# A change to a kernel

A Trainium2 kernel in raw Bass. Each change is traced through the code before it is run; then its result is given, and at the end why.

## The inputs

From the reference program:

~~~python
kernel_name = 'mk_adj_resnorm_d2_adj_r2_6a0649'
~~~

The reference program's inputs, by name, type and shape:

~~~text
x: float32 [2048, 256]
adj: float32 [2048, 2048]
L1_gnn_W_sa: float32 [256, 256]
L1_gnn_a_sa: float32 [1, 512]
L1_gnn_W_gcnb: float32 [256, 256]
L1_gnn_b_gcnb: float32 [256]
L1_gnn_Wa: float32 [1, 512]
L1_gnn_ba: float32 [1]
L1_gnn_Wb: float32 [1, 512]
L1_gnn_bb: float32 [1]
~~~

## The kernel

This version passes the check below.

~~~python
import concourse.bass as bass
from concourse import mybir
from contextlib import ExitStack
P = 128
def two_layer_gnn(nc, x, adj, adj_t, w_cat, a_sa, bias_row, out):
    F32, F32R, I8 = mybir.dt.float32, mybir.dt.float32r, mybir.dt.int8
    ALU, ACT, AX = mybir.AluOpType, mybir.ActivationFunctionType, mybir.AxisListType
    N, D = x.shape
    NB = N // P
    NQ = 4
    QT = NB // NQ
    QC = QT * P
    HALF = N // 2
    KT = D // P
    HC = D + 4
    GC = D + 2
    WC = HC + GC
    LN_EPS, COUNT_EPS, SUM_EPS, SLOPE = 1e-5, 1e-24, 1e-5, 0.01
    ctx = ExitStack()
    with ctx:
        def sb(name, shape, dt, stack=None):
            return (stack or ctx).enter_context(nc.sbuf_tensor(name, shape, dt))
        def bank(name):
            return ctx.enter_context(nc.psum_tensor(name, [P, 512], F32))
        def sem(name):
            return ctx.enter_context(nc.semaphore(name))
        h_hi, h_lo = sb("h_hi", [P, NB, D], F32R), sb("h_lo", [P, NB, D], F32R)
        g_hi, g_lo = sb("g_hi", [P, NB, GC], F32R), sb("g_lo", [P, NB, GC], F32R)
        x1 = sb("x1", [P, NB, D], F32)
        right = sb("right", [P, N], F32)
        blk_hi, blk_lo = sb("blk_hi", [P, NB, P], F32R), sb("blk_lo", [P, NB, P], F32R)
        rows = sb("rows", [P, 2, N], F32)
        cols = sb("cols", [P, 2, N], F32)
        w_f = sb("w_f", [P, KT, WC], F32)
        w_hi, w_lo = sb("w_hi", [P, KT, WC], F32R), sb("w_lo", [P, KT, WC], F32R)
        vr = sb("vr", [P, KT], F32)
        vr_hi, vr_lo = sb("vr_hi", [P, KT, P], F32R), sb("vr_lo", [P, KT, P], F32R)
        xt_hi, xt_lo = sb("xt_hi", [P, KT, P], F32R), sb("xt_lo", [P, KT, P], F32R)
        brow = sb("brow", [P, GC], F32)
        brow_hi, brow_lo = sb("brow_hi", [P, GC], F32R), sb("brow_lo", [P, GC], F32R)
        first_row = sb("first_row", [P, P], F32R)
        ident = sb("ident", [P, P], F32)
        nodecols = sb("nodecols", [P, NB, 3], F32)
        left99, left01 = sb("left99", [P, NB], F32), sb("left01", [P, NB], F32)
        minus_half = sb("minus_half", [P, 1], F32)
        cnt = sb("cnt", [P, 1], F32)
        cnt_g = sb("cnt_g", [P, 1], F32)
        scale = sb("scale", [P, 1], F32)
        deg2 = sb("deg2", [P, 2], F32)
        deg = sb("deg", [P, 1], F32)
        rdeg = sb("rdeg", [P, 2], F32)
        stats, mv = sb("stats", [P, 6], F32), sb("mv", [P, 2], F32)
        var_g, rstd = sb("var_g", [P, 1], F32), sb("rstd", [P, 1], F32)
        y = sb("y", [P, D], F32)
        x1_now = sb("x1_now", [P, D], F32)
        one = ExitStack()
        a_bc = sb("a_bc", [P, 2 * D], F32)
        x_hi, x_lo = sb("x_hi", [P, NB, D], F32R, one), sb("x_lo", [P, NB, D], F32R, one)
        inc = sb("inc", [P, N], F32, one)
        sgn, pos = sb("sgn", [P, N], I8, one), sb("pos", [P, N], I8, one)
        one.close()
        ct_hi, ct_lo = sb("ct_hi", [P, NB, P], F32R), sb("ct_lo", [P, NB, P], F32R)
        e = sb("e", [P, 2, N], F32)
        right01 = sb("right01", [P, N], F32)
        rowsum4 = sb("rowsum4", [P, 2, NQ], F32)
        rowsum, rrow = sb("rowsum", [P, 1], F32), sb("rrow", [P, 1], F32)
        zl, tl, attn = sb("zl", [P, 2], F32), sb("tl", [P, 2], F32), sb("attn", [P, 2], F32)
        coef = sb("coef", [P, 1], F32)
        nb_part = sb("nb_part", [P, D], F32)
        z, th, sig = sb("z", [P, D], F32), sb("th", [P, D], F32), sb("sig", [P, D], F32)
        out_sb = sb("out_sb", [P, 2, D], F32)
        turned = [bank("turned0"), bank("turned1")]
        acc = [bank("acc0"), bank("acc1")]
        ps_x, ps_h, ps_g, ps_r = bank("ps_x"), bank("ps_h"), bank("ps_g"), bank("ps_r")
        rows_in = sem("rows_in")
        rows2_in = sem("rows2_in")
        cols_in = sem("cols_in")
        x_in = [sem(f"x_in{q}") for q in range(NQ)]
        w_in, a_in, b_in = sem("w_in"), sem("a_in"), sem("b_in")
        id0, id1, ones0, ones1 = sem("id0"), sem("id1"), sem("ones0"), sem("ones1")
        half_set, brow0 = sem("half_set"), sem("brow0")
        xhi_done, xlo_done = sem("xhi_done"), sem("xlo_done")
        sgn_done, cnt_done = sem("sgn_done"), sem("cnt_done")
        cntg_done, scale_done = sem("cntg_done"), sem("scale_done")
        inc_done = sem("inc_done")
        deg_done, rdeg_done = sem("deg_done"), sem("rdeg_done")
        turn_done = sem("turn_done")
        hi_done, lo_done = sem("hi_done"), sem("lo_done")
        acc_done, y_done = sem("acc_done"), sem("y_done")
        st_done, mv_done = sem("st_done"), sem("mv_done")
        varg_done, rstd_done = sem("varg_done"), sem("rstd_done")
        x1n_done, x1_kept = sem("x1n_done"), sem("x1_kept")
        xt_done, xthi_done, xtlo_done = sem("xt_done"), sem("xthi_done"), sem("xtlo_done")
        h_done, g_done, r_done = sem("h_done"), sem("g_done"), sem("r_done")
        hhi_done, hlo_done = sem("hhi_done"), sem("hlo_done")
        ghi_done, glo_done = sem("ghi_done"), sem("glo_done")
        right_done, nodecols_done = sem("right_done"), sem("nodecols_done")
        v_done, whi_done, wlo_done, vhi_done, vlo_done = (
            sem("v_done"), sem("whi_done"), sem("wlo_done"), sem("vhi_done"), sem("vlo_done"))
        bhi_done, blo_done = sem("bhi_done"), sem("blo_done")
        left_done, right01_done = sem("left_done"), sem("right01_done")
        arg_done, exp_done, mask_done = sem("arg_done"), sem("exp_done"), sem("mask_done")
        cthi_done, ctlo_done, ctq_used = sem("cthi_done"), sem("ctlo_done"), sem("ctq_used")
        ag_done, eh_done = sem("ag_done"), sem("eh_done")
        zl_done, tl_done, attn_done = sem("zl_done"), sem("tl_done"), sem("attn_done")
        rs_done, rse_done, rrow_done, coef_done = (
            sem("rs_done"), sem("rse_done"), sem("rrow_done"), sem("coef_done"))
        nbp_done, z_done, th_done, sig_done = sem("nbp_done"), sem("z_done"), sem("th_done"), sem("sig_done")
        y2_done, out_done, out_stored = sem("y2_done"), sem("out_done"), sem("out_stored")
        sp_waits, act_waits, pool_waits, dve_waits = sem("sp_waits"), sem("act_waits"), sem("pool_waits"), sem("dve_waits")
        block = ctx.enter_context(nc.Block())
        def once(eng, s, value):
            if not isinstance(value, int) or value > 0:
                eng.wait_ge(s, value)
        def steps(eng, step, first, last):
            lo, hi = 2, NB - 2
            def has(b):
                return {k: 0 <= b - k < NB for k in range(-2, 3)}
            for b in range(first, lo):
                step(b, b % 2, has(b))
            with eng.Fori(lo // 2, hi // 2) as t:
                for s in range(2):
                    step(2 * t + s, s, has(lo))
            for b in range(hi, last + 1):
                step(b, b % 2, has(b))
        def steps2(eng, step):
            step(0, 0, True, False)
            step(1, 1, False, False)
            with eng.Fori(1, NB // 2 - 1) as t:
                for s in range(2):
                    step(2 * t + s, s, False, False)
            step(NB - 2, 0, False, False)
            step(NB - 1, 1, False, True)
        def quarter(t, q):
            return t[:, q * QC:(q + 1) * QC]
        def tiles(t, q):
            return t[:, q * QT:(q + 1) * QT, :].rearrange("p t c -> p (t c)")
        @block.sync
        def _(sp):
            adj_b = adj.rearrange("(b p) n -> b p n", p=P)
            x_v = x.rearrange("(t p) d -> p t d", p=P)
            out_b = out.rearrange("(b p) d -> b p d", p=P)
            sp.dma_start(rows[:, 0, :], adj_b[0]).then_inc(rows_in, 16)
            for q in range(NQ):
                sp.dma_start(x1[:, q * QT:(q + 1) * QT, :], x_v[:, q * QT:(q + 1) * QT, :]).then_inc(x_in[q], 16)
            sp.wait_ge(rows_in, 16)
            sp.dma_start(rows[:, 1, :], adj_b[1]).then_inc(rows_in, 16)
            with sp.Fori(1, NB // 2) as t:
                for s in range(2):
                    b = 2 * t + s
                    sp.wait_ge(rows_in, 16 * b)
                    sp.sem_inc(sp_waits, 1)
                    sp.wait_ge(inc_done, 2 * (b - 2) + 2)
                    sp.sem_inc(sp_waits, 1)
                    sp.dma_start(rows[:, s, :], adj_b[b]).then_inc(rows_in, 16)
            for b in range(2):
                if b:
                    sp.wait_ge(cols_in, 16)
                    sp.wait_ge(rows2_in, 16)
                sp.dma_start(cols[:, b, :], adj_t[b]).then_inc(cols_in, 16)
                sp.wait_ge(inc_done, 2 * (NB - 2 + b) + 2)
                sp.dma_start(rows[:, b, :], adj_b[b]).then_inc(rows2_in, 16)
            def load(b, s):
                sp.wait_ge(rows2_in, 16 * b)
                sp.sem_inc(sp_waits, 1)
                sp.wait_ge(mask_done, NQ * (b - 2) + NQ)
                sp.sem_inc(sp_waits, 1)
                sp.dma_start(rows[:, s, :], adj_b[b]).then_inc(rows2_in, 16)
                sp.wait_ge(cols_in, 16 * b)
                sp.sem_inc(sp_waits, 1)
                sp.wait_ge(ctlo_done, NQ * (b - 2) + NQ)
                sp.sem_inc(sp_waits, 1)
                sp.dma_start(cols[:, s, :], adj_t[b]).then_inc(cols_in, 16)
            def store(b, s, first=False):
                if not first:
                    sp.wait_ge(out_stored, 16 * b)
                    sp.sem_inc(sp_waits, 1)
                sp.wait_ge(out_done, b + 1)
                sp.sem_inc(sp_waits, 1)
                sp.dma_start(out_b[b], out_sb[:, s, :]).then_inc(out_stored, 16)
            LAG = 4
            for b in range(2, LAG + 2):
                load(b, b % 2)
                if b >= LAG:
                    store(b - LAG, b % 2, first=b == LAG)
            with sp.Fori(LAG // 2 + 1, NB // 2) as t:
                for s in range(2):
                    load(2 * t + s, s)
                    store(2 * t + s - LAG, s)
            for b in range(NB - LAG, NB):
                store(b, b % 2)
            sp.wait_ge(out_stored, 16 * NB)
        @block.gpsimd
        def _(pool):
            pool.memset(ident[:, :], 0.0).then_inc(id0, 1)
            pool.memset(minus_half[:, :], -0.5).then_inc(half_set, 1)
            pool.memset(first_row[:, :].bitcast(F32), 0.0).then_inc(ones0, 1)
            pool.memset(brow[:, :], 0.0).then_inc(brow0, 1)
            pool.wait_ge(id0, 1)
            pool.affine_select(out=ident[:, :], in_=ident[:, :], compare_op=ALU.not_equal, fill=1.0, base=0,
                               pattern=[[-1, P]], channel_multiplier=1).then_inc(id1, 1)
            pool.wait_ge(ones0, 1)
            pool.memset(first_row[0:1, :].bitcast(F32), 1.0).then_inc(ones1, 1)
            pool.wait_ge(half_set, 1)
            def rsqrt_of_var(n, n_first):
                once(pool, rstd_done, n)
                pool.wait_ge(mv_done, n + 1)
                pool.sem_inc(pool_waits, 1)
                pool.tensor_scalar(var_g[:, :], mv[:, 1:2], LN_EPS, 1.0, ALU.add, ALU.mult).then_inc(varg_done, 1)
                pool.wait_ge(varg_done, n + 1)
                once(pool, x1n_done, n if n_first else NB)
                if not n_first:
                    once(pool, out_done, n - NB)
                pool.tensor_tensor(rstd[:, :], var_g[:, :], minus_half[:, :], ALU.pow).then_inc(rstd_done, 1)
            def step(b, s, has):
                if has[1]:
                    rsqrt_of_var(b - 1, True)
                if has[-2]:
                    once(pool, scale_done, b + 2)
                    pool.wait_ge(cnt_done, b + 3)
                    pool.sem_inc(pool_waits, 1)
                    pool.tensor_scalar(cnt_g[:, :], cnt[:, :], float(2 * N), COUNT_EPS, ALU.min, ALU.max).then_inc(cntg_done, 1)
                    pool.wait_ge(cntg_done, b + 3)
                    once(pool, inc_done, 2 * (b + 1) + 2 if not isinstance(b, int) or b > -2 else 0)
                    pool.tensor_tensor(scale[:, :], cnt_g[:, :], minus_half[:, :], ALU.pow).then_inc(scale_done, 1)
                if has[1]:
                    pool.wait_ge(x1n_done, b)
                    pool.sem_inc(pool_waits, 1)
                    pool.tensor_copy(x1[:, b - 1, :], x1_now[:, :]).then_inc(x1_kept, 1)
            steps(pool, step, -2, NB)
            def final(b):
                once(pool, y2_done, b)
                pool.wait_ge(th_done, b + 1)
                pool.sem_inc(pool_waits, 1)
                pool.tensor_scalar(sig[:, :], th[:, :], 0.5, 0.5, ALU.mult, ALU.add).then_inc(sig_done, 1)
                pool.wait_ge(sig_done, b + 1)
                once(pool, out_done, b)
                pool.sem_inc(pool_waits, 1)
                pool.tensor_tensor(y[:, :], x1[:, b, :], sig[:, :], ALU.add).then_inc(y2_done, 1)
                rsqrt_of_var(NB + b, False)
            final(0)
            with pool.Fori(1, NB) as b:
                final(b)
        @block.scalar
        def _(act):
            act.dma_start(w_f[:, :, :], w_cat.rearrange("(k p) c -> p k c", p=P)).then_inc(w_in, 16)
            act.dma_start(a_bc[:, :], a_sa.partition_broadcast(P)).then_inc(a_in, 16)
            act.wait_ge(brow0, 1)
            act.dma_start(brow[0:1, :], bias_row).then_inc(b_in, 16)
            def split_hi(n, q):
                act.wait_ge(turn_done, n + 1)
                nc.scalar.copy(tiles(blk_hi, q), turned[q % 2][:, :]).then_inc(hi_done, 1)
            def step(b, s, has):
                for q in range(NQ):
                    if has[-1]:
                        split_hi(NQ * (b + 1) + q, q)
                    if has[-2] and q == 0:
                        act.wait_ge(rows_in, 16 * (b + 3))
                        once(act, cnt_done, b + 2)
                        nc.scalar.activation(sgn[:, :], rows[:, s, :], ACT.Sign).then_inc(sgn_done, 1)
                    if has[-2] and q == 1:
                        act.wait_ge(sgn_done, b + 3)
                        once(act, inc_done, 2 * (b + 1) + 2)
                        once(act, cntg_done, b + 2)
                        nc.scalar.activation(pos[:, :], sgn[:, :], ACT.Relu, accum_out=cnt[:, :]).then_inc(cnt_done, 1)
                    if has[2] and q == 0:
                        act.wait_ge(xt_done, b - 1)
                        nc.scalar.copy(xt_hi[:, :, :].rearrange("p k c -> p (k c)"), ps_x[:, 0:D]).then_inc(xthi_done, 1)
                    if has[2] and q == 2:
                        act.wait_ge(h_done, b - 1)
                        act.sem_inc(act_waits, 1)
                        nc.scalar.copy(h_hi[:, b - 2, :], ps_h[:, 0:D]).then_inc(hhi_done, 1)
                    if has[2] and q == 3:
                        act.wait_ge(g_done, b - 1)
                        act.sem_inc(act_waits, 1)
                        nc.scalar.copy(g_hi[:, b - 2, :], ps_g[:, 0:GC]).then_inc(ghi_done, 1)
                        act.wait_ge(r_done, b - 1)
                        act.sem_inc(act_waits, 1)
                        nc.scalar.copy(right[:, bass.ts(b - 2, P)], ps_r[:, 0:P]).then_inc(right_done, 1)
                if isinstance(b, int) and b == -2:
                    for q in range(NQ):
                        act.wait_ge(x_in[q], 16)
                        nc.scalar.copy(x_hi[:, q * QT:(q + 1) * QT, :], x1[:, q * QT:(q + 1) * QT, :]).then_inc(xhi_done, 1)
            steps(act, step, -2, NB + 1)
            def exps(b, s, q):
                act.wait_ge(arg_done, NQ * b + q + 1)
                if q == 0:
                    act.wait_ge(left_done, 2)
                act.sem_inc(act_waits, 1)
                eq = quarter(e[:, s, :], q)
                nc.scalar.activation(eq, eq, ACT.Exp, bias=left01[:, bass.ds(b, 1)], scale=-1.0).then_inc(exp_done, 1)
            def cols_hi(b, s, q):
                if q == 0:
                    act.wait_ge(cols_in, 16 * (b + 1))
                once(act, ctq_used, NQ * (b - 1) + q + 1)
                nc.scalar.copy(tiles(ct_hi, q), quarter(cols[:, s, :], q)).then_inc(cthi_done, 1)
            def attn_parts(b):
                once(act, attn_done, b)
                act.wait_ge(zl_done, b + 1)
                nc.scalar.activation(tl[:, :], zl[:, :], ACT.Tanh, scale=0.5).then_inc(tl_done, 1)
                once(act, z_done, b)
                act.wait_ge(attn_done, b + 1)
                nc.scalar.activation(nb_part[:, :], acc[1][:, 0:D], ACT.Copy, scale=attn[:, 1:2]).then_inc(nbp_done, 1)
            def final(b):
                once(act, sig_done, b)
                act.wait_ge(z_done, b + 1)
                nc.scalar.activation(th[:, :], z[:, :], ACT.Tanh, scale=0.5).then_inc(th_done, 1)
            for q in range(NQ):
                cols_hi(0, 0, q)
                exps(0, 0, q)
            def step2(b, s, first, last):
                for q in range(NQ):
                    split_hi(NQ * NB + NQ * b + q, q)
                    if q == 0 and not first:
                        final(b - 1)
                    if not last:
                        exps(b + 1, 1 - s, q)
                for q in range(NQ):
                    if not last:
                        cols_hi(b + 1, 1 - s, q)
                    if q == 1:
                        attn_parts(b)
            steps2(act, step2)
            final(NB - 1)
        @block.vector
        def _(dve):
            def split_lo(n, q):
                dve.wait_ge(hi_done, n + 1)
                nc.vector.tensor_tensor(tiles(blk_lo, q), turned[q % 2][:, :], tiles(blk_hi, q).bitcast(F32),
                                        ALU.subtract).then_inc(lo_done, 1)
            def build_inc(b, s, half):
                if half == 0:
                    dve.wait_ge(scale_done, b + 1)
                if not isinstance(b, int) or b > 0:
                    dve.wait_ge(turn_done, NQ * (b - 1) + 2 * half + 2)
                    if half == 0:
                        dve.wait_ge(deg_done, b)
                c = slice(half * HALF, (half + 1) * HALF)
                nc.vector.scalar_tensor_tensor(out=inc[:, c], in0=pos[:, c], scalar=scale[:, :], in1=rows[:, s, c],
                                               op0=ALU.mult, op1=ALU.add, accum_out=deg2[:, half:half + 1]).then_inc(inc_done, 1)
            def layer_norm_stats(n):
                once(dve, varg_done, n)
                once(dve, mv_done, n)
                nc.vector.bn_stats(stats[:, :], y[:, :]).then_inc(st_done, 1)
                dve.wait_ge(st_done, n + 1)
                dve.sem_inc(dve_waits, 1)
                nc.vector.bn_aggr(mv[:, :], stats[:, :]).then_inc(mv_done, 1)
            def step(b, s, has):
                if has[1]:
                    once(dve, x1n_done, b - 1)
                    dve.wait_ge(rdeg_done, b)
                    dve.wait_ge(acc_done, b)
                    nc.vector.scalar_tensor_tensor(out=y[:, :], in0=acc[1 - s][:, 0:D], scalar=rdeg[:, 1 - s:2 - s],
                                                   in1=x1[:, b - 1, :], op0=ALU.mult, op1=ALU.add).then_inc(y_done, 1)
                if has[-1]:
                    build_inc(b + 1, 1 - s, 1)
                if has[1]:
                    dve.wait_ge(y_done, b)
                    layer_norm_stats(b - 1)
                if has[-1]:
                    split_lo(NQ * (b + 1), 0)
                    dve.wait_ge(inc_done, 2 * (b + 1) + 2)
                    once(dve, rdeg_done, b + 1)
                    nc.vector.tensor_tensor(deg[:, :], deg2[:, 0:1], deg2[:, 1:2], ALU.add).then_inc(deg_done, 1)
                if has[2]:
                    dve.wait_ge(xthi_done, b - 1)
                    nc.vector.tensor_tensor(xt_lo[:, :, :].rearrange("p k c -> p (k c)"), ps_x[:, 0:D],
                                            xt_hi[:, :, :].rearrange("p k c -> p (k c)").bitcast(F32),
                                            ALU.subtract).then_inc(xtlo_done, 1)
                if has[-1]:
                    once(dve, y_done, b)
                    dve.wait_ge(deg_done, b + 2)
                    nc.vector.reciprocal(rdeg[:, 1 - s:2 - s], deg[:, :]).then_inc(rdeg_done, 1)
                    split_lo(NQ * (b + 1) + 1, 1)
                if has[1]:
                    dve.wait_ge(rstd_done, b)
                    once(dve, xt_done, b - 1)
                    once(dve, x1_kept, b - 1)
                    nc.vector.tensor_scalar(x1_now[:, :], y[:, :], mv[:, 0:1], rstd[:, :], ALU.subtract,
                                            ALU.mult).then_inc(x1n_done, 1)
                if has[-1]:
                    split_lo(NQ * (b + 1) + 2, 2)
                if has[-2]:
                    build_inc(b + 2, s, 0)
                if has[2]:
                    dve.wait_ge(hhi_done, b - 1)
                    nc.vector.tensor_copy(nodecols[:, b - 2, :], ps_h[:, D:D + 3]).then_inc(nodecols_done, 1)
                    nc.vector.tensor_tensor(h_lo[:, b - 2, :], ps_h[:, 0:D], h_hi[:, b - 2, :].bitcast(F32),
                                            ALU.subtract).then_inc(hlo_done, 1)
                if has[-1]:
                    split_lo(NQ * (b + 1) + 3, 3)
                if has[2]:
                    dve.wait_ge(ghi_done, b - 1)
                    nc.vector.tensor_tensor(g_lo[:, b - 2, :], ps_g[:, 0:GC], g_hi[:, b - 2, :].bitcast(F32),
                                            ALU.subtract).then_inc(glo_done, 1)
                if isinstance(b, int) and b == -2:
                    for q in range(NQ):
                        dve.wait_ge(xhi_done, q + 1)
                        t = slice(q * QT, (q + 1) * QT)
                        nc.vector.tensor_tensor(x_lo[:, t, :], x1[:, t, :], x_hi[:, t, :].bitcast(F32),
                                                ALU.subtract).then_inc(xlo_done, 1)
                if isinstance(b, int) and b == 0:
                    dve.wait_ge(w_in, 16)
                    dve.wait_ge(a_in, 16)
                    for k in range(KT):
                        for i, to in enumerate((w_f[:, k, D:D + 1], vr[:, k:k + 1])):
                            n = 2 * k + i
                            if n:
                                dve.wait_ge(v_done, n)
                            nc.vector.scalar_tensor_tensor(out=products, in0=w_f[:, k, 0:D], scalar=1.0,
                                                           in1=a_bc[:, i * D:(i + 1) * D], op0=ALU.mult, op1=ALU.mult,
                                                           accum_out=to).then_inc(v_done, 1)
                    dve.wait_ge(v_done, 2 * KT)
                    nc.vector.tensor_copy(w_hi[:, :, :], w_f[:, :, :]).then_inc(whi_done, 1)
                    for k in range(KT):
                        nc.vector.tensor_copy(vr_hi[:, k, :], vr[:, k:k + 1].to_broadcast([P, P])).then_inc(vhi_done, 1)
                    dve.wait_ge(b_in, 16)
                    nc.vector.tensor_copy(brow_hi[:, :], brow[:, :]).then_inc(bhi_done, 1)
                    dve.wait_ge(whi_done, 1)
                    nc.vector.tensor_tensor(w_lo[:, :, :], w_f[:, :, :], w_hi[:, :, :].bitcast(F32),
                                            ALU.subtract).then_inc(wlo_done, 1)
                    dve.wait_ge(vhi_done, KT)
                    for k in range(KT):
                        nc.vector.tensor_tensor(vr_lo[:, k, :], vr[:, k:k + 1].to_broadcast([P, P]),
                                                vr_hi[:, k, :].bitcast(F32), ALU.subtract).then_inc(vlo_done, 1)
                    dve.wait_ge(bhi_done, 1)
                    nc.vector.tensor_tensor(brow_lo[:, :], brow[:, :], brow_hi[:, :].bitcast(F32),
                                            ALU.subtract).then_inc(blo_done, 1)
            products = h_lo[:, 0, :]
            steps(dve, step, -2, NB + 1)
            def arg(b, s, q):
                if not isinstance(b, int) or b > 1:
                    dve.wait_ge(turn_done, NQ * NB + NQ * (b - 2) + q + 1)
                nc.vector.scalar_tensor_tensor(out=quarter(e[:, s, :], q), in0=quarter(right, q),
                                               scalar=left99[:, bass.ds(b, 1)], in1=quarter(right01, q),
                                               op0=ALU.add, op1=ALU.max).then_inc(arg_done, 1)
            def mask(b, s, q):
                dve.wait_ge(exp_done, NQ * b + q + 1)
                if q == 0:
                    dve.wait_ge(rows2_in, 16 * (b + 1))
                    if not isinstance(b, int) or b > 1:
                        dve.wait_ge(rs_done, b - 1)
                eq = quarter(e[:, s, :], q)
                nc.vector.scalar_tensor_tensor(out=eq, in0=quarter(rows[:, s, :], q), scalar=0.0, in1=eq,
                                               op0=ALU.not_equal, op1=ALU.mult,
                                               accum_out=rowsum4[:, s, q:q + 1]).then_inc(mask_done, 1)
            def cols_lo(b, s, q):
                dve.wait_ge(cthi_done, NQ * b + q + 1)
                nc.vector.tensor_tensor(tiles(ct_lo, q), quarter(cols[:, s, :], q), tiles(ct_hi, q).bitcast(F32),
                                        ALU.subtract).then_inc(ctlo_done, 1)
            def logits(b):
                once(dve, tl_done, b)
                dve.wait_ge(ag_done, b + 1)
                nc.vector.tensor_tensor(zl[:, :], acc[1][:, D:D + 2], nodecols[:, b, 1:3], ALU.add).then_inc(zl_done, 1)
                dve.wait_ge(mask_done, NQ * b + NQ)
            def rowsums(b, s):
                once(dve, rse_done, b)
                nc.vector.reduce_sum(rowsum[:, :], rowsum4[:, s, :], axis=AX.X).then_inc(rs_done, 1)
            def coefficients(b):
                once(dve, coef_done, b)
                once(dve, nbp_done, b)
                dve.wait_ge(tl_done, b + 1)
                nc.vector.tensor_scalar(attn[:, :], tl[:, :], 0.5, 0.5, ALU.mult, ALU.add).then_inc(attn_done, 1)
                dve.wait_ge(rs_done, b + 1)
                nc.vector.tensor_scalar(rrow[:, :], rowsum[:, :], SUM_EPS, None, ALU.add).then_inc(rse_done, 1)
                dve.wait_ge(rse_done, b + 1)
                nc.vector.reciprocal(rrow[:, :], rrow[:, :]).then_inc(rrow_done, 1)
                dve.wait_ge(rrow_done, b + 1)
                dve.wait_ge(attn_done, b + 1)
                once(dve, z_done, b)
                nc.vector.tensor_tensor(coef[:, :], rrow[:, :], attn[:, 0:1], ALU.mult).then_inc(coef_done, 1)
            def combine(b):
                once(dve, th_done, b)
                dve.wait_ge(eh_done, b + 1)
                dve.wait_ge(nbp_done, b + 1)
                dve.wait_ge(coef_done, b + 1)
                nc.vector.scalar_tensor_tensor(out=z[:, :], in0=acc[0][:, 0:D], scalar=coef[:, :], in1=nb_part[:, :],
                                               op0=ALU.mult, op1=ALU.add).then_inc(z_done, 1)
            def stats2(b):
                dve.wait_ge(y2_done, b + 1)
                layer_norm_stats(NB + b)
            def finish(b, s):
                dve.wait_ge(rstd_done, NB + b + 1)
                if not isinstance(b, int) or b > 1:
                    dve.wait_ge(out_stored, 16 * (b - 1))
                nc.vector.tensor_scalar(out_sb[:, s, :], y[:, :], mv[:, 0:1], rstd[:, :], ALU.subtract,
                                        ALU.mult).then_inc(out_done, 1)
            dve.wait_ge(nodecols_done, NB)
            nc.vector.tensor_scalar(left99[:, :], nodecols[:, :, 0], 1.0 - SLOPE, None, ALU.mult).then_inc(left_done, 1)
            nc.vector.tensor_scalar(left01[:, :], nodecols[:, :, 0], -SLOPE, None, ALU.mult).then_inc(left_done, 1)
            dve.wait_ge(left_done, 2)
            for q in range(NQ):
                dve.wait_ge(right_done, QT * (q + 1))
                nc.vector.tensor_scalar(quarter(right01, q), quarter(right, q), SLOPE, None, ALU.mult).then_inc(right01_done, 1)
                cols_lo(0, 0, q)
                dve.wait_ge(right01_done, q + 1)
                arg(0, 0, q)
            for q in range(NQ):
                mask(0, 0, q)
            def step2(b, s, first, last):
                if not first:
                    combine(b - 1)
                for q in range(NQ):
                    split_lo(NQ * NB + NQ * b + q, q)
                    if not last:
                        arg(b + 1, 1 - s, q)
                    if q == 2 and not first:
                        stats2(b - 1)
                for q in range(NQ):
                    if q == 1:
                        logits(b)
                        rowsums(b, s)
                    if not last:
                        cols_lo(b + 1, 1 - s, q)
                    if q == 0 and not first:
                        finish(b - 1, 1 - s)
                    if q == 1:
                        coefficients(b)
                    if not last:
                        mask(b + 1, 1 - s, q)
            steps2(dve, step2)
            combine(NB - 1)
            stats2(NB - 1)
            finish(NB - 1, (NB - 1) % 2)
        @block.tensor
        def _(pe):
            def transpose_quarter(n, src, q):
                if not isinstance(n, int) or n >= 2:
                    pe.wait_ge(lo_done, n - 1)
                for t in range(QT):
                    last = nc.tensor.transpose(turned[q % 2][:, t * P:(t + 1) * P],
                                               src[:, (q * QT + t) * P:(q * QT + t + 1) * P], ident[:, :])
                last.then_inc(turn_done, 1)
            def three(dst, hi, lo, mv_hi, mv_lo, start, stop):
                nc.tensor.matmul(dst, hi, mv_hi, start=start, stop=False)
                nc.tensor.matmul(dst, hi, mv_lo, start=False, stop=False)
                return nc.tensor.matmul(dst, lo, mv_hi, start=False, stop=stop)
            def product_quarter(dst, a_hi, a_lo, m_hi, m_lo, q, last_stops=True):
                for t in range(q * QT, (q + 1) * QT):
                    last = three(dst, a_hi[:, t, :], a_lo[:, t, :], m_hi[:, t, :], m_lo[:, t, :],
                                 t == 0, last_stops and t == NB - 1)
                return last
            def project(dst, c0, c1):
                for k in range(KT):
                    last = three(dst, xt_hi[:, k, :], xt_lo[:, k, :], w_hi[:, k, c0:c1], w_lo[:, k, c0:c1],
                                 k == 0, k == KT - 1)
                return last
            pe.wait_ge(id1, 1)
            def step(b, s, has):
                for q in range(NQ):
                    if has[0]:
                        pe.wait_ge(lo_done, NQ * b + q + 1)
                        if isinstance(b, int) and b == 0:
                            pe.wait_ge(xlo_done, q + 1)
                        if q == 0 and (not isinstance(b, int) or b > 1):
                            pe.wait_ge(y_done, b - 1)
                        last = product_quarter(acc[s][:, 0:D], blk_hi, blk_lo, x_hi, x_lo, q)
                        if q == NQ - 1:
                            last.then_inc(acc_done, 1)
                    if has[-1]:
                        if q % 2 == 0:
                            pe.wait_ge(inc_done, 2 * (b + 1) + q // 2 + 1)
                        transpose_quarter(NQ * (b + 1) + q, inc, q)
                    if has[2] and q == 1:
                        pe.wait_ge(xtlo_done, b - 1)
                        if isinstance(b, int) and b == 2:
                            pe.wait_ge(wlo_done, 1)
                            pe.wait_ge(vlo_done, KT)
                            pe.wait_ge(blo_done, 1)
                        else:
                            pe.wait_ge(hlo_done, b - 2)
                        project(ps_h[:, 0:HC], 0, HC).then_inc(h_done, 1)
                    if has[2] and q == 2:
                        if not isinstance(b, int) or b > 2:
                            pe.wait_ge(glo_done, b - 2)
                        project(ps_g[:, 0:GC], HC, WC).then_inc(g_done, 1)
                    if has[2] and q == 3:
                        if not isinstance(b, int) or b > 2:
                            pe.wait_ge(right_done, b - 2)
                        for k in range(KT):
                            last = three(ps_r[:, 0:P], vr_hi[:, k, :], vr_lo[:, k, :], xt_hi[:, k, :], xt_lo[:, k, :],
                                         k == 0, k == KT - 1)
                        last.then_inc(r_done, 1)
                    if has[1] and q == 3:
                        pe.wait_ge(x1n_done, b)
                        if not isinstance(b, int) or b > 1:
                            pe.wait_ge(xtlo_done, b - 1)
                        for k in range(KT):
                            last = nc.tensor.transpose(ps_x[:, k * P:(k + 1) * P], x1_now[:, k * P:(k + 1) * P], ident[:, :])
                        last.then_inc(xt_done, 1)
            def pe_steps():
                def has(b):
                    return {k: 0 <= b - k < NB for k in range(-2, 3)}
                for b in range(-1, 4):
                    step(b, b % 2, has(b))
                with pe.Fori(2, NB // 2 - 1) as t:
                    for s in range(2):
                        step(2 * t + s, s, has(4))
                for b in range(NB - 2, NB + 2):
                    step(b, b % 2, has(b))
            pe_steps()
            pe.wait_ge(ones1, 1)
            def step2(b, s, first, last):
                for q in range(NQ):
                    pe.wait_ge(ctlo_done, NQ * b + q + 1)
                    if q == 0:
                        if first:
                            pe.wait_ge(glo_done, NB - 1)
                            pe.wait_ge(y_done, NB)
                        else:
                            pe.wait_ge(nbp_done, b)
                            pe.wait_ge(zl_done, b)
                    if q == NQ - 1 and first:
                        pe.wait_ge(glo_done, NB)
                    product_quarter(acc[1][:, 0:GC], ct_hi, ct_lo, g_hi, g_lo, q, last_stops=False).then_inc(ctq_used, 1)
                    if q == NQ - 1:
                        nc.tensor.matmul(acc[1][:, 0:GC], first_row[:, :], brow_hi[:, :], start=False, stop=False)
                        nc.tensor.matmul(acc[1][:, 0:GC], first_row[:, :], brow_lo[:, :], start=False,
                                         stop=True).then_inc(ag_done, 1)
                    pe.wait_ge(mask_done, NQ * b + q + 1)
                    transpose_quarter(NQ * NB + NQ * b + q, e[:, s, :], q)
                for q in range(NQ):
                    pe.wait_ge(lo_done, NQ * NB + NQ * b + q + 1)
                    if q == 0:
                        if first:
                            pe.wait_ge(hlo_done, NB)
                        else:
                            pe.wait_ge(z_done, b)
                    last_mm = product_quarter(acc[0][:, 0:D], blk_hi, blk_lo, h_hi, h_lo, q)
                last_mm.then_inc(eh_done, 1)
            steps2(pe, step2)
_OUT = (2048, 256)
def kernel(x, adj, L1_gnn_W_sa, L1_gnn_a_sa, L1_gnn_W_gcnb, L1_gnn_b_gcnb, L1_gnn_Wa, L1_gnn_ba, L1_gnn_Wb, L1_gnn_bb):
    import numpy as np
    import concourse.bacc as bacc
    from concourse import mybir as mb
    from concourse.bass_utils import run_bass_kernel_spmd
    x, adj = np.asarray(x), np.asarray(adj)
    w_sa, w_g = np.asarray(L1_gnn_W_sa), np.asarray(L1_gnn_W_gcnb)
    wa, wb = np.asarray(L1_gnn_Wa), np.asarray(L1_gnn_Wb)
    n, d = x.shape
    gap = np.zeros((d, 1), np.float32)
    adj_t = adj.reshape(n // 128, 128, n // 128, 128).transpose(0, 3, 2, 1).reshape(n // 128, 128, n)
    arrays = {
        "x": x,
        "adj": adj,
        "adj_t": adj_t,
        "w_cat": np.concatenate([w_sa, gap, wa[:, d:].T, wb[:, d:].T, gap, w_g, wa[:, :d].T, wb[:, :d].T], axis=1),
        "a_sa": np.asarray(L1_gnn_a_sa),
        "bias_row": np.concatenate([np.asarray(L1_gnn_b_gcnb), np.asarray(L1_gnn_ba), np.asarray(L1_gnn_bb)])[None],
    }
    arrays = {k: np.ascontiguousarray(v) for k, v in arrays.items()}
    nc = bacc.Bacc("TRN2", target_bir_lowering=False, num_devices=1)
    args = [nc.dram_tensor(k, v.shape, mb.dt.from_np(v.dtype), kind="ExternalInput").ap() for k, v in arrays.items()]
    args.append(nc.dram_tensor("out", _OUT, mb.dt.float32, kind="ExternalOutput").ap())
    two_layer_gnn(nc, *args)
    r = run_bass_kernel_spmd(nc, [arrays], core_ids=[0])
    return r.results[0]["out"]
~~~

## The check

Each version is built for the chip and then run in the instruction-level simulator with its race detector on. The run must end, and the outputs must be finite and agree with the reference within bounds. A version can fail by a data race, a semaphore race, a deadlock, NaN or inf, wrong values, a read of memory that it has not written, or a refusal by the build. The simulator fills memory that was never written with NaN and refuses most reads of bytes that still belong to an earlier tile.

## Change 1, to the kernel above

~~~diff
--- before.py
+++ after.py
@@ -33,8 +33,7 @@
         cols = sb("cols", [P, 2, N], F32)
         w_f = sb("w_f", [P, KT, WC], F32)
         w_hi, w_lo = sb("w_hi", [P, KT, WC], F32R), sb("w_lo", [P, KT, WC], F32R)
-        vr = sb("vr", [P, KT], F32)
-        vr_hi, vr_lo = sb("vr_hi", [P, KT, P], F32R), sb("vr_lo", [P, KT, P], F32R)
+        wide = sb("wide", [P, P], F32)
         xt_hi, xt_lo = sb("xt_hi", [P, KT, P], F32R), sb("xt_lo", [P, KT, P], F32R)
         brow = sb("brow", [P, GC], F32)
         brow_hi, brow_lo = sb("brow_hi", [P, GC], F32R), sb("brow_lo", [P, GC], F32R)
@@ -95,8 +94,7 @@
         hhi_done, hlo_done = sem("hhi_done"), sem("hlo_done")
         ghi_done, glo_done = sem("ghi_done"), sem("glo_done")
         right_done, nodecols_done = sem("right_done"), sem("nodecols_done")
-        v_done, whi_done, wlo_done, vhi_done, vlo_done = (
-            sem("v_done"), sem("whi_done"), sem("wlo_done"), sem("vhi_done"), sem("vlo_done"))
+        v_done, whi_done, wlo_done, wide_done = sem("v_done"), sem("whi_done"), sem("wlo_done"), sem("wide_done")
         bhi_done, blo_done = sem("bhi_done"), sem("blo_done")
         left_done, right01_done = sem("left_done"), sem("right01_done")
         arg_done, exp_done, mask_done = sem("arg_done"), sem("exp_done"), sem("mask_done")
@@ -252,6 +250,9 @@
                 nc.scalar.copy(tiles(blk_hi, q), turned[q % 2][:, :]).then_inc(hi_done, 1)
             def step(b, s, has):
                 for q in range(NQ):
+                    if has[2] and q == 0:
+                        act.wait_ge(xt_done, b - 1)
+                        nc.scalar.copy(xt_hi[:, :, :].rearrange("p k c -> p (k c)"), ps_x[:, 0:D]).then_inc(xthi_done, 1)
                     if has[-1]:
                         split_hi(NQ * (b + 1) + q, q)
                     if has[-2] and q == 0:
@@ -263,13 +264,12 @@
                         once(act, inc_done, 2 * (b + 1) + 2)
                         once(act, cntg_done, b + 2)
                         nc.scalar.activation(pos[:, :], sgn[:, :], ACT.Relu, accum_out=cnt[:, :]).then_inc(cnt_done, 1)
-                    if has[2] and q == 0:
-                        act.wait_ge(xt_done, b - 1)
-                        nc.scalar.copy(xt_hi[:, :, :].rearrange("p k c -> p (k c)"), ps_x[:, 0:D]).then_inc(xthi_done, 1)
                     if has[2] and q == 2:
                         act.wait_ge(h_done, b - 1)
                         act.sem_inc(act_waits, 1)
                         nc.scalar.copy(h_hi[:, b - 2, :], ps_h[:, 0:D]).then_inc(hhi_done, 1)
+                        once(act, r_done, b - 2)
+                        nc.scalar.copy(wide[:, :], ps_h[:, D + 3:D + 4].to_broadcast([P, P])).then_inc(wide_done, 1)
                     if has[2] and q == 3:
                         act.wait_ge(g_done, b - 1)
                         act.sem_inc(act_waits, 1)
@@ -310,16 +310,17 @@
                 exps(0, 0, q)
             def step2(b, s, first, last):
                 for q in range(NQ):
+                    if q > 0 and not last:
+                        exps(b + 1, 1 - s, q - 1)
                     split_hi(NQ * NB + NQ * b + q, q)
                     if q == 0 and not first:
                         final(b - 1)
-                    if not last:
-                        exps(b + 1, 1 - s, q)
-                for q in range(NQ):
-                    if not last:
+                if not last:
+                    for q in range(NQ):
                         cols_hi(b + 1, 1 - s, q)
-                    if q == 1:
-                        attn_parts(b)
+                        if q == 0:
+                            exps(b + 1, 1 - s, NQ - 1)
+                attn_parts(b)
             steps2(act, step2)
             final(NB - 1)
         @block.vector
@@ -352,21 +353,21 @@
                     dve.wait_ge(acc_done, b)
                     nc.vector.scalar_tensor_tensor(out=y[:, :], in0=acc[1 - s][:, 0:D], scalar=rdeg[:, 1 - s:2 - s],
                                                    in1=x1[:, b - 1, :], op0=ALU.mult, op1=ALU.add).then_inc(y_done, 1)
-                if has[-1]:
-                    build_inc(b + 1, 1 - s, 1)
+                if has[2]:
+                    dve.wait_ge(xthi_done, b - 1)
+                    nc.vector.tensor_tensor(xt_lo[:, :, :].rearrange("p k c -> p (k c)"), ps_x[:, 0:D],
+                                            xt_hi[:, :, :].rearrange("p k c -> p (k c)").bitcast(F32),
+                                            ALU.subtract).then_inc(xtlo_done, 1)
                 if has[1]:
                     dve.wait_ge(y_done, b)
                     layer_norm_stats(b - 1)
+                if has[-1]:
+                    build_inc(b + 1, 1 - s, 1)
                 if has[-1]:
                     split_lo(NQ * (b + 1), 0)
                     dve.wait_ge(inc_done, 2 * (b + 1) + 2)
                     once(dve, rdeg_done, b + 1)
                     nc.vector.tensor_tensor(deg[:, :], deg2[:, 0:1], deg2[:, 1:2], ALU.add).then_inc(deg_done, 1)
-                if has[2]:
-                    dve.wait_ge(xthi_done, b - 1)
-                    nc.vector.tensor_tensor(xt_lo[:, :, :].rearrange("p k c -> p (k c)"), ps_x[:, 0:D],
-                                            xt_hi[:, :, :].rearrange("p k c -> p (k c)").bitcast(F32),
-                                            ALU.subtract).then_inc(xtlo_done, 1)
                 if has[-1]:
                     once(dve, y_done, b)
                     dve.wait_ge(deg_done, b + 2)
@@ -403,7 +404,7 @@
                     dve.wait_ge(w_in, 16)
                     dve.wait_ge(a_in, 16)
                     for k in range(KT):
-                        for i, to in enumerate((w_f[:, k, D:D + 1], vr[:, k:k + 1])):
+                        for i, to in enumerate((w_f[:, k, D:D + 1], w_f[:, k, D + 3:D + 4])):
                             n = 2 * k + i
                             if n:
                                 dve.wait_ge(v_done, n)
@@ -412,17 +413,11 @@
                                                            accum_out=to).then_inc(v_done, 1)
                     dve.wait_ge(v_done, 2 * KT)
                     nc.vector.tensor_copy(w_hi[:, :, :], w_f[:, :, :]).then_inc(whi_done, 1)
-                    for k in range(KT):
-                        nc.vector.tensor_copy(vr_hi[:, k, :], vr[:, k:k + 1].to_broadcast([P, P])).then_inc(vhi_done, 1)
                     dve.wait_ge(b_in, 16)
                     nc.vector.tensor_copy(brow_hi[:, :], brow[:, :]).then_inc(bhi_done, 1)
                     dve.wait_ge(whi_done, 1)
                     nc.vector.tensor_tensor(w_lo[:, :, :], w_f[:, :, :], w_hi[:, :, :].bitcast(F32),
                                             ALU.subtract).then_inc(wlo_done, 1)
-                    dve.wait_ge(vhi_done, KT)
-                    for k in range(KT):
-                        nc.vector.tensor_tensor(vr_lo[:, k, :], vr[:, k:k + 1].to_broadcast([P, P]),
-                                                vr_hi[:, k, :].bitcast(F32), ALU.subtract).then_inc(vlo_done, 1)
                     dve.wait_ge(bhi_done, 1)
                     nc.vector.tensor_tensor(brow_lo[:, :], brow[:, :], brow_hi[:, :].bitcast(F32),
                                             ALU.subtract).then_inc(blo_done, 1)
@@ -498,26 +493,27 @@
             for q in range(NQ):
                 mask(0, 0, q)
             def step2(b, s, first, last):
-                if not first:
-                    combine(b - 1)
                 for q in range(NQ):
-                    split_lo(NQ * NB + NQ * b + q, q)
                     if not last:
                         arg(b + 1, 1 - s, q)
+                    if q == 0 and not first:
+                        combine(b - 1)
+                    split_lo(NQ * NB + NQ * b + q, q)
                     if q == 2 and not first:
                         stats2(b - 1)
-                for q in range(NQ):
-                    if q == 1:
-                        logits(b)
-                        rowsums(b, s)
-                    if not last:
+                if not last:
+                    mask(b + 1, 1 - s, 0)
+                    for q in range(NQ):
                         cols_lo(b + 1, 1 - s, q)
-                    if q == 0 and not first:
-                        finish(b - 1, 1 - s)
-                    if q == 1:
-                        coefficients(b)
-                    if not last:
-                        mask(b + 1, 1 - s, q)
+                        if q == 0 and not first:
+                            finish(b - 1, 1 - s)
+                        if q < NQ - 1:
+                            mask(b + 1, 1 - s, q + 1)
+                elif not first:
+                    finish(b - 1, 1 - s)
+                logits(b)
+                rowsums(b, s)
+                coefficients(b)
             steps2(dve, step2)
             combine(NB - 1)
             stats2(NB - 1)
@@ -565,10 +561,10 @@
                         pe.wait_ge(xtlo_done, b - 1)
                         if isinstance(b, int) and b == 2:
                             pe.wait_ge(wlo_done, 1)
-                            pe.wait_ge(vlo_done, KT)
                             pe.wait_ge(blo_done, 1)
                         else:
                             pe.wait_ge(hlo_done, b - 2)
+                            pe.wait_ge(wide_done, b - 2)
                         project(ps_h[:, 0:HC], 0, HC).then_inc(h_done, 1)
                     if has[2] and q == 2:
                         if not isinstance(b, int) or b > 2:
@@ -577,10 +573,8 @@
                     if has[2] and q == 3:
                         if not isinstance(b, int) or b > 2:
                             pe.wait_ge(right_done, b - 2)
-                        for k in range(KT):
-                            last = three(ps_r[:, 0:P], vr_hi[:, k, :], vr_lo[:, k, :], xt_hi[:, k, :], xt_lo[:, k, :],
-                                         k == 0, k == KT - 1)
-                        last.then_inc(r_done, 1)
+                        pe.wait_ge(wide_done, b - 1)
+                        nc.tensor.transpose(ps_r[:, 0:P], wide[:, :], ident[:, :]).then_inc(r_done, 1)
                     if has[1] and q == 3:
                         pe.wait_ge(x1n_done, b)
                         if not isinstance(b, int) or b > 1:
~~~

### Trace

1. The hunks, in order. Here N = 2048, D = 256, NB = 16, KT = 2, QT = 4, HC = 260.
- `vr`, `vr_hi`, `vr_lo` go; `wide` [128, 128] fp32 comes.
- `vhi_done`, `vlo_done` go; `wide_done` comes.
- ScalarE step: the `xt_hi` copy out of `ps_x` moves ahead of `split_hi` at q = 0.
- ScalarE step, q = 2: a new copy from `ps_h[:, D+3:D+4]`, broadcast, into `wide`, after `once(act, r_done, b - 2)`.
- ScalarE step2: `exps`, `cols_hi`, `attn_parts` reordered.
- VectorE step: `xt_lo` moves to second place; `build_inc(b + 1, 1 - s, 1)` moves behind the statistics.
- VectorE b = 0: the second accumulator goes to `w_f[:, k, 259]`; the `vr` splits go.
- VectorE step2: `arg`, `combine`, `mask`, `finish`, `logits` reordered.
- TensorE: `vlo_done` wait goes; `wide_done` waits come; `ps_r` is filled by a transpose of `wide`.

2. The value of `right`. `w_cat` has gap columns at 256 and 259 (`w_sa, gap, wa, wb, gap`). The accumulator writes column 259 for k = 0, 1, and `dve.wait_ge(v_done, 2 * KT)` stands before the `w_hi` copy. `project(ps_h[:, 0:HC], 0, HC)` covers columns 0..259, so `ps_h[p, 259]` is node p's right score. `wide[p, j]` holds it for all j; the transpose gives `ps_r[j, p]`, which is the row broadcast that `right` needs. The product reads `w_f[:, k, 0:D]` only, so it does not touch column 259. Values hold.

3. Removed waits. `dve.wait_ge(vhi_done, KT)` and `pe.wait_ge(vlo_done, KT)` guarded only the `vr` buffers. TensorE at b = 2 keeps `wlo_done >= 1`, which covers column 259 in both halves.

4. The buffer `wide`. Writer: ScalarE step b, giving `wide_done = b - 1`. Reader: TensorE q = 3 after `pe.wait_ge(wide_done, b - 1)`; b = 2 needs 1, b = 17 needs 16, and 16 copies are made. The overwrite at step b waits `r_done >= b - 2`, the transpose of step b - 1; at b = 2 the value is 0 and no reader came before. `ps_r` keeps `right_done >= b - 2`. The source is PSUM read by ScalarE and the transpose input is fp32 SBUF, both allowed engines. TensorE's next write of `ps_h` at step b waits `wide_done >= b - 2` and `hlo_done >= b - 2`; for b = 3 both are 1, from step 2. That write-after-read is closed.

5. The bank `ps_h`: do ScalarE and VectorE read it at once? The ScalarE lines at q = 2:
`nc.scalar.copy(h_hi[:, b - 2, :], ps_h[:, 0:D]).then_inc(hhi_done, 1)`
`once(act, r_done, b - 2)`
`nc.scalar.copy(wide[:, :], ps_h[:, D + 3:D + 4]...).then_inc(wide_done, 1)`
The VectorE lines:
`dve.wait_ge(hhi_done, b - 1)`
`nc.vector.tensor_copy(nodecols[:, b - 2, :], ps_h[:, D:D + 3])`
`nc.vector.tensor_tensor(h_lo[:, b - 2, :], ps_h[:, 0:D], ...)`
Before the change the `h_hi` copy was ScalarE's only read of this bank, and `hhi_done` handed the bank to VectorE. Now ScalarE reads it again after that increment. At b = 2, `hhi_done` becomes 1, VectorE is released, and ScalarE's only wait before the `wide` copy, on `r_done`, is for 0 and holds nothing.

6. Does any chain order them? VectorE never waits on `wide_done`. Its last earlier waits in step b are `split_lo(NQ * (b + 1) + 2, 2)` on `hi_done`, and the waits in `build_inc(b + 2, s, 0)`. ScalarE's `split_hi` for q = 2 comes before the `h_hi` copy, so `hi_done = 15` at b = 2 says nothing of `wide`. `scale_done` comes through `cnt_done` from ScalarE's q = 1. `turn_done >= 4(b + 1) + 2` is TensorE's q = 1 transpose, before `project`. In the other direction ScalarE waits `r_done >= b - 2`, from TensorE's step b - 1, not on `nodecols_done` or `hlo_done`. At b = 9: `hhi_done = 8`, `r_done >= 7` is from step 8. At b = 17: the same, with no split or `build_inc` in between. No order exists on any of the 16 trips. Both accesses cover all 128 partitions of one bank. The Trainium skill, "PSUM — Partial Sum Buffer", states that two engines on the same bank and quadrant collide, a ScalarE read against a VectorE read included, even at disjoint columns. Columns 259 and 0..258 are disjoint, and that gives no protection. This is a PSUM bank conflict, first at b = 2.

7. Does phase 1 hang earlier? ScalarE step b opens with `xt_done >= b - 1`, from TensorE step b - 1, q = 3. That needs `x1n_done >= b - 1` (VectorE step b - 1) and `wide_done >= b - 2` (ScalarE step b - 1, q = 2). All belong to step b - 1. VectorE's `xt_lo` waits `xthi_done >= b - 1`, ScalarE's first act of step b. TensorE q = 0 waits `inc_done >= 2(b + 1) + 1`, from VectorE step b - 1. TensorE q = 1 waits `xtlo_done >= b - 1`, now earlier. `build_inc(b + 1, ., 1)` waits `turn_done >= 4b + 4`, the end of step b - 1; the statistics before it wait `varg_done >= b - 1`, GpSimd step b - 1. ScalarE q = 1 waits `inc_done >= 2(b + 1) + 2`, which depends on none of ScalarE's later lines. `ps_x` stays ordered by `xthi_done` and `xtlo_done >= b - 1`. No cycle.

8. Phase 2, first loop. `arg(b + 1, q)` waits `turn_done >= 64 + 4(b - 1) + q + 1`, from step b - 1. `exps(b + 1, q - 1)` waits on `arg(b + 1, q - 1)`, issued before `split_lo(q - 1)`. `split_hi(q)` needs the transpose, which needs `lo_done >= n - 1` and `mask_done` of block b, made in step b - 1. `combine(b - 1)` needs `eh_done`, `nbp_done`, `coef_done >= b`, all from step b - 1. Counts stay in q order.

9. Phase 2, second loop. `mask(b + 1, 0)` needs exp q = 0, done in loop one. `cols_hi(b + 1, q)` waits `ctq_used >= 4b + q + 1`, TensorE's first loop. `exps(b + 1, 3)` follows `cols_hi(0)`; `mask(b + 1, 3)` follows `cols_lo(2)`. `attn_parts(b)` waits `zl_done`, which VectorE reaches after `cols_lo(3)`, and all four `cols_hi` come before it. The wait `rs_done >= b - 1` in `mask(b + 1, ...)` becomes `rs_done >= b`, the row sum of block b - 1, which used slot 1 - s. `finish(b - 1)` waits `out_stored >= 16(b - 2)`; store b - 3 follows load b + 1, which needs `mask_done` and `ctlo_done` of block b - 1, long made. At b = 15 the `elif` issues `finish(14)`. `acc[1]` reads stay ordered by `zl_done` and `attn_done`. No hang and no open access here.

10. Forecast. One fault stands: the `wide` copy on ScalarE and VectorE's `nodecols` and `h_lo` reads share bank `ps_h` with no semaphore between them, on every trip from b = 2. The lack of order holds on every schedule. Nothing found comes before it. The run is expected to stop on a PSUM bank conflict; the doubt is whether the detector counts read against read, which the Trainium skill does not say.

Verdict before the run: it fails with a data race (chance of passing: 14 in 100).

### Result

The version failed with a data race.

~~~text
PsumBankConflict: PSUM bank conflict (core 0): DVE READ(ps_h) and the earlier Activation READ(ps_h) both use PSUM bank 5, partitions 0-31, and nothing orders them: the earlier instruction is Activation instruction #35 and engine DVE is only synchronized with Activation instructions through #34.
Prior Instruction I-579 : ACT TensorCopy wait:S[r_done]>=R[Activation_tmp_570] out=[dt.float32@wide_set:[[128, 128], [1, 128]]] in=[dt.float32@ps_h_set+259:[[512, 128], [0, 128]]]  update:S[wide_done]++1
Current Instruction I-1194 : DVE TensorCopy out=[dt.float32@nodecols_set:R[DVE_tmp_1201][[48, 128], [1, 3]]] in=[dt.float32@ps_h_set+256:[[512, 128], [1, 3]]]  update:S[nodecols_done]++1
~~~

## Why change 1 failed

Another version passed the same check. Against the failing version:

~~~diff
--- before.py
+++ after.py
@@ -266,10 +266,9 @@
                         nc.scalar.activation(pos[:, :], sgn[:, :], ACT.Relu, accum_out=cnt[:, :]).then_inc(cnt_done, 1)
                     if has[2] and q == 2:
                         act.wait_ge(h_done, b - 1)
-                        act.sem_inc(act_waits, 1)
-                        nc.scalar.copy(h_hi[:, b - 2, :], ps_h[:, 0:D]).then_inc(hhi_done, 1)
                         once(act, r_done, b - 2)
                         nc.scalar.copy(wide[:, :], ps_h[:, D + 3:D + 4].to_broadcast([P, P])).then_inc(wide_done, 1)
+                        nc.scalar.copy(h_hi[:, b - 2, :], ps_h[:, 0:D]).then_inc(hhi_done, 1)
                     if has[2] and q == 3:
                         act.wait_ge(g_done, b - 1)
                         act.sem_inc(act_waits, 1)
~~~

The change gives ScalarE a second read of bank `ps_h`, placed after the instruction that releases VectorE. The order on ScalarE at q = 2 is the `h_hi` copy with `then_inc(hhi_done, 1)`, then `once(act, r_done, b - 2)`, then the `wide` copy from `ps_h[:, D + 3:D + 4]`. VectorE passes `dve.wait_ge(hhi_done, b - 1)` and copies `ps_h[:, D:D + 3]` into `nodecols`. It never waits on `wide_done`. The message names this pair: I-579 reads at offset 259, I-1194 at offset 256, and VectorE is synchronized through #34 while the `wide` copy is #35. In the kernel before the change, the `h_hi` copy was ScalarE's only read of `ps_h`, so `hhi_done` handed the bank over.

The rule comes from the Trainium skill, "PSUM — Partial Sum Buffer": two engines may not access one bank and quadrant at once, even two reads at disjoint columns. The message agrees with it.

The repair puts the `wide` copy ahead of the `h_hi` copy, so `hhi_done` rides on ScalarE's last read of the bank. The same page calls ScalarE's queue strict FIFO, and the repair rests on that order. It is a cure, not a silencing. A chip would be harmed wherever the two reads overlap: the page reports a collision error and mostly wrong data for colliding readers.

The trace in hindsight. Steps 5 and 6 decided it, with the right pair and the right rule. Step 6's "first at b = 2" fits the message: the `Fori` loop in `steps` begins at b = 2, so the registers in the printed instructions do not exclude that trip. Counted in the code with the three DMA starts, that trip's `h_hi` copy is ScalarE's 34th instruction and its `wide` copy the 35th. The result settles step 10's doubt: the detector counts a read against a read. The pass of the repaired version bears out steps 7 to 9 in the simulator.

To carry over. When a change adds a read of a PSUM bank on one engine, check that it stands before the increment that releases another engine into that bank. Two reads by two engines at different columns of one bank and quadrant still need an order.
